# A change to a kernel

A Trainium2 kernel in raw Bass. Each change is traced through the code before it is run; then its result is given, and at the end why.

## The inputs

From the reference program:

~~~python
kernel_name = 'mk_sandwich_d2_jaxref_r8_ab87f9'
~~~

The reference program's inputs, by name, type and shape:

~~~text
L0_attn_hidden_states: float32 [2, 1024, 256]
L0_attn_W_qkv: float32 [256, 6144]
L0_attn_W_ab: float32 [256, 2080]
L0_attn_conv_w: float32 [6144, 4]
L0_attn_A_log: float32 [16]
L0_attn_dt_bias: float32 [16]
L0_attn_o_norm_w: float32 [128]
L0_attn_W_o: float32 [2048, 256]
L0_ffn_gate_w: int32 [1024, 256]
L0_ffn_gate_scale: float32 [1024]
L0_ffn_up_w: int32 [1024, 256]
L0_ffn_up_scale: float32 [1024]
L0_ffn_down_w: int32 [256, 1024]
L0_ffn_down_scale: float32 [256]
L1_attn_W_qkv: float32 [256, 768]
L1_attn_b_qkv: float32 [768]
L1_attn_W_dense: float32 [256, 256]
L1_attn_b_dense: float32 [256]
L1_ffn_w_router: float32 [256, 16]
L1_ffn_we1: float32 [16, 256, 128]
L1_ffn_we3: float32 [16, 256, 128]
L1_ffn_we2: float32 [16, 128, 256]
L1_ffn_ws1: float32 [256, 512]
L1_ffn_ws3: float32 [256, 512]
L1_ffn_ws2: float32 [512, 256]
~~~

## The kernel

This version passes the check below. Parts that the changes do not touch are left out, as marked.

~~~python
from contextlib import ExitStack
import numpy as np
import concourse.bass as bass
from concourse import mybir
F32 = mybir.dt.float32
BF16 = mybir.dt.bfloat16
I32 = mybir.dt.int32
ALU = mybir.AluOpType
ACT = mybir.ActivationFunctionType
AX = mybir.AxisListType
ds = bass.ds
P = 128
B, T, D = 2, 1024, 256
NC = T // P
# ... lines 15 to 31 left out
AH, AD = 16, 16
# ... lines 33 to 39 left out
class PerSlot:
    def __init__(self, sem, n, lead=1):
        self.sem, self.n, self.lead = sem, n, lead
    def after(self, s):
        return (s + self.lead + 1) * self.n
    def step(self, s, k):
        return (s + self.lead) * self.n + k
    def before(self, s):
        return (s + self.lead) * self.n
class Counter:
    def __init__(self, sem):
        self.sem, self.v = sem, 0
# ... lines 52 to 59 left out
    def sem(self, name, ctx=None):
        x = (ctx or self.ctx).enter_context(self.nc.semaphore(name))
        if ctx is not None:
            self.phase.append(x)
        return x
# ... lines 65 to 71 left out
def residual_and_norm(nc, tools, tag, bank, ident, half, X, Y, put, x_in=None, store=None, loads_ahead=None):
    DEPTH = 4
    AHEAD = 2
    with ExitStack() as ctx:
# ... lines 76 to 98 left out
        with nc.Block() as block:
# ... lines 100 to 112 left out
            def _(dve):
                if x_in is not None:
                    dve.wait_ge(x_loaded, 16 * B)
                if Y:
# ... lines 117 to 122 left out
                    nc.vector.tensor_scalar(rstd[:, :, :, 0], mv[:, :, :, 1], LN_EPS, None, ALU.add).then_inc(y_var, 1)
# ... lines 124 to 140 left out
                nc.vector.tensor_scalar(rstd2[:, :, :, 0], mv2[:, :, :, 1], LN_EPS, None, ALU.add).then_inc(x_var, 1)
# ... lines 142 to 149 left out
            def _(pool):
                if Y:
# ... lines 152 to 155 left out
                    for t in range(NC * B):
                        pool.wait_ge(y_normed, t + 1)
                        nc.gpsimd.tensor_tensor(X[:, t // B, t % B, :], X[:, t // B, t % B, :], yn[:, t // B, t % B, :],
                                                ALU.add).then_inc(x_added, 1)
# ... lines 160 to 188 left out
class BlockNorm:
# ... lines 190 to 201 left out
        sem = lambda name: tools.sem(tag + "_" + name, ctx)
# ... lines 203 to 206 left out
    def dve_stats_y(self, dve, n, made=None, quads=None):
# ... lines 208 to 218 left out
        nc.vector.tensor_scalar(self.rstd[:, 4 * n:4 * n + 4], self.mv[:, 4 * n:4 * n + 4, 1], LN_EPS, None, ALU.add).then_inc(self.y_var, 1)
# ... lines 220 to 228 left out
    def dve_stats_x(self, dve, n):
# ... lines 230 to 238 left out
        nc.vector.tensor_scalar(self.rstd2[:, 4 * n:4 * n + 4], self.mv2[:, 4 * n:4 * n + 4, 1], LN_EPS, None, ALU.add).then_inc(self.x_var, 1)
# ... lines 240 to 251 left out
    def pool_y(self, pool, n):
# ... lines 253 to 256 left out
        for j in range(4):
# ... lines 258 to 260 left out
            nc.gpsimd.tensor_tensor(self.X[:, c, b, :], self.X[:, c, b, :], self.yn[:, t % 2, :], ALU.add).then_inc(self.x_added, 1)
# ... lines 262 to 285 left out
def delta_rule(nc, tools, bank, cst, X, Xc, Acc, A_qkv, A_ab, A_conv, A_alog, A_dt, A_onorm, A_wo):
    ident, half, cumsum_mask, ones, ident16, causal16, level_masks = cst
    with ExitStack() as ctx:
        def sb(name, shape, dt=F32):
            return tools.sb("dr_" + name, shape, dt, ctx)
        def sem(name):
            return tools.sem("dr_" + name, ctx)
# ... lines 293 to 308 left out
        S = sb("S", [P, U, P])
# ... lines 310 to 330 left out
        with ExitStack() as ctx1, nc.Block() as block:
# ... lines 332 to 364 left out
            def _(pe):
                pe.wait_ge(ab_loaded, 64)
                for c in range(NC):
                    for b in range(B):
                        t = (c * B + b) * 2 * H
                        for k in range(KD):
                            last = nc.tensor.matmul(bank[0][:, t:t + 2 * H], Xc[:, c, k, b, HALO:CW], Wab[:, k, :],
                                                    start=(t == 0 and k == 0), stop=(k == KD - 1), skip_group_check=True)
# ... lines 373 to 404 left out
            def _(dve):
                nc.vector.tensor_tensor(sel[:], ident[:, 0:H], ident[:, H:2 * H], ALU.add).then_inc(sel_steps, 1)
                dve.wait_ge(sel_steps, 1)
                nc.vector.tensor_tensor(sel[:], sel[:], ident[:, 2 * H:3 * H], ALU.add).then_inc(sel_steps, 1)
# ... lines 409 to 415 left out
                nc.vector.tensor_tensor(z[:], ab[:, :, 0:H], dtb_all, ALU.add).then_inc(abs_steps, 1)
# ... lines 417 to 421 left out
                nc.vector.scalar_tensor_tensor(g_all[:], z[:], 0.0, absz[:], ALU.max, ALU.add).then_inc(g_steps, 1)
# ... lines 423 to 427 left out
                nc.vector.tensor_scalar(beta[:], beta[:], 1.0, None, ALU.add).then_inc(beta_steps, 1)
# ... lines 429 to 503 left out
        def per_slot(name, n, first):
            x = PerSlot(sem(name), n, lead=2)
            if first > -2:
                credited.append((x.sem, (first + 2) * n))
# ... lines 508 to 594 left out
        with nc.Block() as block:
            @block.sync
            def _(sp):
# ... lines 598 to 621 left out
                def inverse_to_memory(s):
                    sp.wait_ge(base_done.sem, base_done.step(s, 1))
# ... lines 624 to 636 left out
                def pair_of_heads(q, more):
                    for c in range(NC):
# ... lines 639 to 652 left out
                        if more and c == NC - 3:
                            for i in range(6):
                                sp.wait_ge(projected.sem, projected.step(s, i + 1))
                                settled()
                                sp.wait_ge(convolved.sem, convolved.step(s, i + 1))
# ... lines 658 to 671 left out
            def _(pool):
# ... lines 673 to 690 left out
                def base_case(s, first, last):
                    if first == 1:
                        pool.wait_ge(am_in.sem, am_in.before(s))
                        pool.wait_ge(x_out.sem, x_out.before(s))
                    for k in range(first, last):
                        n = BLK - 1 - k
                        prod = Dm[:, 0:k * n].rearrange("p (i j) -> p i j", j=n)
                        if k > 1:
                            pool.wait_ge(base_steps.sem, base_steps.step(s, 2 * (k - 1)))
# ... lines 700 to 702 left out
                        pool.wait_ge(base_steps.sem, base_steps.step(s, 2 * k - 1))
                        nc.gpsimd.tensor_tensor(Db[:, 0:k, k + 1:], Db[:, 0:k, k + 1:], prod, ALU.add).then_inc(base_steps.sem, 1)
                def base_out(s):
# ... lines 706 to 708 left out
                    pool.wait_ge(base_done.sem, base_done.step(s, 1))
# ... lines 710 to 738 left out
                def out_factors(s, c):
# ... lines 740 to 743 left out
                    pool.wait_ge(f_steps.sem, f_steps.step(s, 1))
                    nc.gpsimd.tensor_tensor(f2[:], f1[:], r, ALU.mult).then_inc(f_steps.sem, 1)
                    pool.wait_ge(f_steps.sem, f_steps.step(s, 2))
                    settled()
                    nc.gpsimd.tensor_scalar(f3[:], f2[:], 1.0 / DK, LN_EPS * DK, ALU.mult, ALU.add).then_inc(f_steps.sem, 1)
                    pool.wait_ge(f_steps.sem, f_steps.step(s, 3))
                    nc.gpsimd.tensor_tensor(f4[:], f3[:], half_u[:, 0:U], ALU.pow).then_inc(f_steps.sem, 1)
                    pool.wait_ge(f_steps.sem, f_steps.step(s, 4))
# ... lines 752 to 775 left out
            def _(act):
# ... lines 777 to 780 left out
                def first_tap(s, i, silu_done=None):
                    kind, hh = i // 2, i % 2
                    act.wait_ge(projected.sem, projected.step(s, i + 1))
# ... lines 784 to 787 left out
                def qk_to_silu(s, c):
                    act.wait_ge(convolved.sem, convolved.step(s - 1, 4))
# ... lines 790 to 846 left out
                def copy_level(s, c, l):
                    T, X = Tm[:, (c - 1) % 2], Xm[:, ring(c, -1)]
                    for gi in range(2):
                        act.wait_ge(tx_ready.sem, tx_ready.step(s, 2 * (l - FIRST) + gi + 1))
# ... lines 851 to 913 left out
            def _(dve):
                def convolve(s, i):
# ... lines 916 to 919 left out
                    for j in range(1, TAPS):
                        if j == 1:
                            dve.wait_ge(tapped.sem, tapped.step(s, i + 1))
                        else:
                            dve.wait_ge(taps.sem, taps.step(s, n + j - 1))
                        ins = nc.vector.scalar_tensor_tensor(out, src[:, :, j:j + P], cw[:, hh, kind, j:j + 1], out,
                                                             ALU.mult, ALU.add)
                        ins.then_inc((taps if j < TAPS - 1 else convolved).sem, 1)
                def right_sides(s, c):
# ... lines 929 to 931 left out
                    for u in range(U):
                        nc.vector.scalar_tensor_tensor(RHS[:, u, :], bank[5][:, u * P:(u + 1) * P], vecB[:, 0, u:u + 1],
                                                       Vn[:, ring(c, -2), u, :], ALU.mult, ALU.add).then_inc(rhs_ready.sem, 1)
# ... lines 935 to 955 left out
                def add_out(s, c):
                    dve.wait_ge(out_ready.sem, out_ready.after(s))
                    acc = Acc[:, (c - 2) % NC, :, :].rearrange("p b d -> p (b d)")
                    nc.vector.tensor_tensor(acc, acc, bank[7][:], ALU.add).then_inc(out_added.sem, 1)
                def copy_norms(s):
                    dve.wait_ge(ss_ready.sem, ss_ready.after(s))
                    dve.wait_ge(nk_ready.sem, nk_ready.before(s))
                    nc.vector.tensor_scalar(ss[:, U:2 * U], bank[3][:, ss_at], L2_EPS, None, ALU.add).then_inc(ss_copied.sem, 1)
                    dve.wait_ge(k_summed.sem, k_summed.after(s))
                    nc.vector.tensor_scalar(ss[:, 0:U], ssk[:], L2_EPS, None, ALU.add).then_inc(ss_copied.sem, 1)
# ... lines 966 to 971 left out
                def make_am(s, c):
# ... lines 973 to 975 left out
                    for u in range(U):
                        dve.wait_ge(kq_ready.sem, kq_ready.step(s, u // 2 + 1))
# ... lines 978 to 982 left out
                def mask_level(s, l):
                    for gi in range(2):
                        dve.wait_ge(at_ready.sem, at_ready.step(s, 2 * (l - FIRST) + gi + 1))
# ... lines 986 to 1037 left out
            def _(pe):
                def project(s, c, i, W_wait=None):
# ... lines 1040 to 1042 left out
                    if i == 0 and c > -2:
                        pe.wait_ge(convolved.sem, convolved.step(s - 1, 5))
                    elif i == 1 and c > -2:
                        pe.wait_ge(convolved.sem, convolved.before(s))
                    elif i > 1:
                        pe.wait_ge(convolved.sem, convolved.step(s, i - 1))
# ... lines 1049 to 1052 left out
                def project_gate(s, c, front, W_wait=None):
# ... lines 1054 to 1056 left out
                    for b in range(B):
                        for k in range(KD):
                            last = nc.tensor.matmul(bank[4][:, b * 2 * P:(b + 1) * 2 * P], Xc[:, (c - 2) % NC, k, b, HALO:CW],
                                                    Wg[:, k, :, :], start=(b == 0 and k == 0), stop=(k == KD - 1),
                                                    skip_group_check=True)
# ... lines 1062 to 1066 left out
                def sum_decays(s, c, hp):
                    pe.wait_ge(k_copied.sem, k_copied.after(s))
                    nc.tensor.matmul(bank[7][:], ident16[:], causal16[:], start=True, stop=False, skip_group_check=True)
                    for hh in range(2):
                        last = nc.tensor.matmul(bank[7][:].rearrange("p (b h n) -> p b h n", b=B, h=2)[:, :, hh, :],
                                                Sel[:, ds(2 * hp + hh, 1), :].rearrange("p a n -> p (a n)"),
                                                GT[:, (c + 1) % NC, :].rearrange("p (b n) -> p b n", b=B),
                                                start=False, stop=True, skip_group_check=True)
# ... lines 1075 to 1087 left out
                def sum_squares(s):
                    pe.wait_ge(q_squared.sem, q_squared.after(s))
                    pe.wait_ge(ss_copied.sem, ss_copied.before(s))
                    for u in range(U):
                        at = ss_at.start + u
                        last = nc.tensor.matmul(bank[3][:, at:at + 1], Qsq[:, u, :], ones[:, 0:1], start=True, stop=True)
# ... lines 1094 to 1127 left out
                def output(s, W_wait=None):
# ... lines 1129 to 1131 left out
                    for b in range(B):
                        for hh in range(2):
                            last = nc.tensor.matmul(bank[7][:, b * D:(b + 1) * D], ZT[:, 2 * b + hh, :], Wo[:, hh, :],
                                                    start=(b == 0 and hh == 0), stop=(hh == 1), skip_group_check=True)
# ... lines 1136 to 1138 left out
                def multiply_at(s, c, l):
                    A, T = AM[:, ring(c, -1), :, 0, :], Tm[:, (c - 1) % 2]
# ... lines 1141 to 1144 left out
                    for gi in range(2):
# ... lines 1146 to 1148 left out
                        if l > FIRST:
                            pe.wait_ge(tx_copied.sem, tx_copied.step(s, 2 * (l - FIRST - 1) + gi + 1))
                            settled()
                        for u in range(2):
# ... lines 1153 to 1157 left out
                            elif l == 5:
                                for r in (0, 64):
                                    last = nc.tensor.matmul(b[r + 32:r + 64, u * 32:(u + 1) * 32], A[r:r + 32, v, r + 32:r + 64],
                                                            T[r:r + 32, v, r:r + 32], start=True, stop=True, tile_position=(r, r + 32))
                            else:
                                last = nc.tensor.matmul(b[64:P, u * 64:(u + 1) * 64], A[0:64, v, 64:P], T[0:64, v, 0:64],
                                                        start=True, stop=True, tile_position=(0, 64))
                        last.then_inc(at_ready.sem, 1)
                def multiply_tx(s, c, l):
                    x = Xm[:, ring(c, -1)]
                    for gi in range(2):
                        b = bank[2 + gi]
                        pe.wait_ge(masked.sem, masked.step(s, 2 * (l - FIRST) + gi + 1))
                        if l > FIRST:
                            settled()
                        for u in range(2):
# ... lines 1174 to 1181 left out
                            elif l == 5:
                                nc.tensor.matmul(b[32:64, 128 + u * 32:128 + (u + 1) * 32], x[32:64, v, 32:64], W5[32:64, v, :],
                                                 start=True, stop=True, tile_position=(32, 32))
                                for r in (0, 64):
                                    last = nc.tensor.matmul(b[r:r + 32, 256 + u * 32:256 + (u + 1) * 32], W5[r + 32:r + 64, v, :],
                                                            x[r + 32:r + 64, v, r + 32:r + 64], start=True, stop=True,
                                                            tile_position=(r + 32, r))
                            else:
                                last = nc.tensor.matmul(b[0:64, 256 + u * 64:256 + (u + 1) * 64], W6[64:P, v, :], x[64:P, v, 64:P],
                                                        start=True, stop=True, tile_position=(64, 0))
# ... lines 1192 to 1245 left out
class FfnWeights:
# ... lines 1247 to 1275 left out
    def convert(self, engine, act, i):
        act.wait_ge(self.piece_loaded[i], 16)
        engine.tensor_scalar(self.Wf[:, i // 2, (i % 2) * FI:(i % 2 + 1) * FI], self.Wi[:, i % self.DEPTH, :], -128.0, None,
                             ALU.add).then_inc(self.made, 1)
class AttentionWeights:
    LOADED = 16 * (2 * KD + 3)
    def __init__(self, tools, ctx, first, A_wq, A_bq, A_cs, A_wv, A_bv):
        self.A = A_wq, A_bq, A_cs, A_wv, A_bv
        self.QP = tools.sb("at_QP", [P, 3, 2, KD, B, T], BF16, ctx)
        self.Wq = tools.sb("at_Wq", [P, KD, 4, D], F32, first)
        self.Wv = tools.sb("at_Wv", [P, KD, D], F32, first)
        self.bq = tools.sb("at_bq", [P, 4, KD], F32, first)
        self.cs = tools.sb("at_cs", [P, 2, T], F32, first)
        self.bv = tools.sb("at_bv", [P, D], F32, first)
        self.loaded = tools.sem("at_w_loaded", first)
# ... lines 1291 to 1298 left out
def ffn_to_queries(nc, tools, bank, ident, half, X, XT, Yt, sums, ffn, att, experts):
    IT = FI // P
    with ExitStack() as ctx:
        def sb(name, shape, dt=F32):
            return tools.sb("fq_" + name, shape, dt, ctx)
        def sem(name):
            return tools.sem("fq_" + name, ctx)
# ... lines 1306 to 1337 left out
        with nc.Block() as block:
# ... lines 1339 to 1486 left out
            def _(dve):
# ... lines 1488 to 1499 left out
                def rotate(n, i):
# ... lines 1501 to 1505 left out
                    for part, dst in ((0, QF), (1, Qs)):
                        tab = cs[:, part, n * 2 * P:(n + 1) * 2 * P].rearrange("p (a n) -> p a n", a=1).broadcast_to([P, B, 2 * P])
                        last = nc.vector.scalar_tensor_tensor(per_batch(dst[:, i % 2, :]), per_batch(bank[p + part][:]),
                                                              bq[:, 2 * a + part, m:m + 1], tab, ALU.add, ALU.mult)
                    last.then_inc(rotated, 1)
                    dve.wait_ge(rotated, k + 1)
                    nc.vector.tensor_tensor(QF[:, i % 2, :], QF[:, i % 2, :], Qs[:, i % 2, :], ALU.add).then_inc(summed, 1)
# ... lines 1513 to 1522 left out
                def add_values(n):
                    for j in range(4):
                        c, b = tile(n, j)
                        dve.wait_ge(v_ready, 4 * n + j + 1)
                        nc.vector.tensor_tensor(Yt[:, c, b, :], bank[4 + j % 2][:, 0:D], bv[:], ALU.add).then_inc(v_added, 1)
# ... lines 1528 to 1572 left out
                    if more:
                        n1.dve_apply_y(dve, r + 1)
                    take_rest(r - 1, 1)
                    rotate(r - 1, 2)
                    take_lo(r - 1, 1)
                    gated(r, 7)
                    if more:
                        n1.dve_stats_x(dve, r + 1)
                    take_rest(r - 1, 2)
                    rotate(r - 1, 3)
                    take_lo(r - 1, 2)
                    add_values(r - 1)
                    take_rest(r - 1, 3)
                    if more:
                        n1.dve_norm_x(dve, r + 1, n2.transposed, 4 * (r - 1) + 2)
                    take_lo(r - 1, 3)
                    scale_y(r)
                last = NBLK - 1
                n2.dve_stats_y(dve, last, y_scaled)
                n2.dve_apply_y(dve, last)
                n2.dve_stats_x(dve, last)
                n2.dve_norm_x(dve, last)
                for i in range(4):
                    rotate(last, i)
                    if i > 0:
                        take_lo(last, i - 1)
                    take_rest(last, i)
                add_values(last)
                take_lo(last, 3)
            @block.gpsimd
            def _(pool):
                n1.pool_y(pool, 0)
                n1.pool_x(pool, 0)
                n1.pool_y(pool, 1)
                n1.pool_x(pool, 1)
                for r in range(1, NBLK):
                    n2.pool_y(pool, r - 1)
                    n2.pool_x(pool, r - 1)
                    if r + 1 < NBLK:
                        n1.pool_y(pool, r + 1)
                        n1.pool_x(pool, r + 1)
                n2.pool_y(pool, NBLK - 1)
                n2.pool_x(pool, NBLK - 1)
        tools.clear()
def attend(nc, tools, PS, bank, ident16, causal16, diag16, XT, Yt, sums, weights):
    with ExitStack() as ctx:
        def sb(name, shape, dt=F32):
            return tools.sb("at_" + name, shape, dt, ctx)
        def sem(name):
            return tools.sem("at_" + name)
        TERMS = ((0, 0), (0, 1), (1, 0), (1, 1), (0, 2), (2, 0))
        MR = 3
        ROWS = MR + len(TERMS) * AD
        RQ = 3
        STRIP = 32
        QP = weights.QP
        V = Yt[:].rearrange("p c b (h d) -> p c b h d", d=AD)
        qs = sb("qs", [ROWS, RQ, B, T], BF16)
        ks = sb("ks", [ROWS, RQ, B, T], BF16)
        zrow = sb("zrow", [MR, T], BF16)
        mx = sb("mx", [P, B, NC])
        mrest = sb("mrest", [P, B, NC])
        mp = sb("mp", [P, MR, B, NC], BF16)
        Vu = sb("Vu", [P, 2, B, NC, STRIP])
        OT = sb("OT", [B * STRIP, 2, T])
        first = [kt * NC - kt * (kt - 1) // 2 for kt in range(4)] + [0, 26, 29, 31]
        PT = sb("PT", [P, B, 32, P])
        AOT = XT[:].rearrange("p k (b t) -> p k b t", b=B)
        pieces = [(kt, i, 4 - i % 4) for kt in range(NC) for i in sorted({kt} | {j for j in range(0, NC, 4) if j > kt})]
        NPC = len(pieces)
        heads_loaded = [sem(f"heads_loaded{i}") for i in range(RQ)]
        LOADS = B + 2 * len(TERMS)
        rows_set = sem("rows_set")
        scored = PerSlot(sem("scored"), B * NC, lead=0)
        maxed = PerSlot(sem("maxed"), B * NC, lead=0)
        max_split = PerSlot(sem("max_split"), 4, lead=0)
        max_turned = PerSlot(sem("max_turned"), 1, lead=0)
        max_copied = [PerSlot(sem(f"max_copied{b}"), 1, lead=0) for b in range(B)]
        scored_t = PerSlot(sem("scored_t"), B * NPC, lead=0)
        exped = PerSlot(sem("exped"), B * NPC, lead=0)
# ... lines 1653 to 1658 stand in the diff
            @block.sync
            def _(sp):
                def load_head(h):
                    loaded = heads_loaded[h % RQ]
                    if h >= RQ:
                        sp.wait_ge(scored_t.sem, scored_t.after(h - RQ))
                    r = (h % 8) * AD
                    for n, parts in enumerate(TERMS):
                        at = MR + n * AD
                        for a, dst in enumerate((qs, ks)):
                            sp.dma_start(dst[at:at + AD, h % RQ, :, :], QP[r:r + AD, parts[a], a, h // 8, :, :]).then_inc(loaded, 16)
                    if h == 0:
                        sp.wait_ge(rows_set, 1)
                    for b in range(B):
                        sp.dma_start(qs[0:MR, h % RQ, b, :], zrow[:]).then_inc(loaded, 16)
                def store_head(h):
                    out = stored[h % 2]
                    sp.wait_ge(kept.sem, kept.after(h))
                    r = (h % 8) * AD
                    for b in range(B):
                        o = b * STRIP
                        sp.dma_start(AOT[r:r + AD, h // 8, b, :], OT[o:o + AD, h % 2, :]).then_inc(out.sem, 16)
                        sp.dma_start(sums[r:r + AD, h // 8, b, :], OT[o + AD:o + 2 * AD, h % 2, :]).then_inc(out.sem, 16)
                for h in range(AH):
                    load_head(h)
                    if h >= RQ + 1:
                        store_head(h - RQ - 1)
                for h in range(AH - RQ - 1, AH):
                    store_head(h)
                for i in range(2):
                    sp.wait_ge(stored[i].sem, stored[i].after(AH // 2 - 1))
            @block.gpsimd
            def _(pool):
                nc.gpsimd.memset(zrow[:], 0.0).then_inc(rows_set, 1)
                nc.gpsimd.memset(ks[0:MR, 0, :, :], 1.0).then_inc(rows_set, 1)
                nc.gpsimd.memset(ks[0:MR, 1:RQ, :, :], 1.0).then_inc(rows_set, 1)
                nc.gpsimd.memset(Vu[:, :, :, :, AD:], 1.0).then_inc(rows_set, 1)
                for h in range(AH):
                    if h >= 2:
                        pool.wait_ge(pv_ready.sem, pv_ready.after(h - 2))
                    nc.gpsimd.tensor_copy(Vu[:, h % 2, :, :, 0:AD], V[:, :, :, h, :].rearrange("p c b d -> p b c d")).then_inc(v_staged.sem, 1)
            @block.tensor
            def _(pe):
                def score(s, i):
                    if i == 0:
                        pe.wait_ge(heads_loaded[s % RQ], 16 * LOADS * (s // RQ + 1))
                    for b in range(B):
                        if i == 0 and s > 0:
                            pe.wait_ge(max_copied[b].sem, max_copied[b].after(s - 1))
                        if i > 0:
                            pe.wait_ge(maxed.sem, maxed.step(s, B * (i - 1) + b + 1))
                        for g4 in range(i // 4 + 1):
                            cols = min(4, i + 1 - g4 * 4) * P
                            diag = g4 == i // 4
                            bk = bank[2 * b + g4]
                            last = nc.tensor.matmul(bk[:, 0:cols], qs[:, s % RQ, b, i * P:(i + 1) * P],
                                                    ks[:, s % RQ, b, g4 * 4 * P:g4 * 4 * P + cols], start=True, stop=not diag,
                                                    skip_group_check=True)
                            if diag:
                                last = nc.tensor.matmul(bk[:, cols - P:cols], ident16[:], diag16[:], start=False, stop=True,
                                                        skip_group_check=True)
                        last.then_inc(scored.sem, 1)
                def turn_max(s):
                    pe.wait_ge(max_split.sem, max_split.after(s))
                    for b in range(B):
                        for i in range(NC):
                            last = nc.tensor.matmul(bank[2 * b + i // 4][0:MR, (i % 4) * P:(i % 4 + 1) * P], mp[:, :, b, i], ident16[:],
                                                    start=True, stop=True)
                    last.then_inc(max_turned.sem, 1)
                def score_t(s, n):
                    kt, i, tiles = pieces[n]
                    for b in range(B):
                        if n == 0:
                            pe.wait_ge(max_copied[b].sem, max_copied[b].after(s))
                            if s > 0:
                                pe.wait_ge(exped.sem, exped.step(s - 1, B * (NPC - 1) + b + 1))
                        else:
                            pe.wait_ge(exped.sem, exped.step(s, B * (n - 1) + b + 1))
                        bk = bank[4 + b]
                        diag = i == kt
                        last = nc.tensor.matmul(bk[:, 0:tiles * P], ks[:, s % RQ, b, kt * P:(kt + 1) * P],
                                                qs[:, s % RQ, b, i * P:(i + tiles) * P], start=True, stop=not diag,
                                                skip_group_check=True)
                        if diag:
# ... lines 1743 to 1764 stand in the diff
                    score(0, i)
                turn_max(0)
                for s in range(AH):
                    before, more = s > 0, s + 1 < AH
                    score_t(s, 0)
# ... lines 1770 to 1782 stand in the diff
                    score_t(s, 4)
                    if before:
                        pv(s - 1, 7)
                    score_t(s, 5)
                    if more:
                        score(s + 1, 3)
                    score_t(s, 6)
                    if more:
                        score(s + 1, 4)
# ... lines 1792 to 1814 stand in the diff
                    for n, (kt, i, tiles) in enumerate(pieces):
                        at = first[kt] + i - kt
                        for b in range(B):
                            act.wait_ge(scored_t.sem, scored_t.step(s, B * n + b + 1))
                            nc.scalar.activation(PT[:, b, at:at + tiles, :], bank[4 + b][:, 0:tiles * P].rearrange("p (a n) -> p a n", n=P),
                                                 ACT.Exp, scale=AD ** -0.5).then_inc(exped.sem, 1)
                def copy_max(s, b):
                    act.wait_ge(max_turned.sem, max_turned.after(s))
                    nc.scalar.activation(qs[0:MR, s % RQ, b, :], PS[0:MR, 2 * b:2 * b + 2, :].rearrange("p a n -> p (a n)"), ACT.Copy
                                         ).then_inc(max_copied[b].sem, 1)
                copy_max(0, 1)
                for s in range(AH):
                    exps(s)
                    if s + 1 < AH:
                        copy_max(s + 1, 1)
            @block.vector
            def _(dve):
                def row_max(s, i):
                    for b in range(B):
                        dve.wait_ge(scored.sem, scored.step(s, B * i + b + 1))
                        nc.vector.reduce_max(mx[:, b, i:i + 1], PS[:, 2 * b:2 * b + 2, :].rearrange("p a n -> p (a n)")[:, 0:(i + 1) * P],
                                             axis=AX.X).then_inc(maxed.sem, 1)
                def split_max(s):
                    dve.wait_ge(maxed.sem, maxed.after(s))
                    if s > 0:
                        dve.wait_ge(max_turned.sem, max_turned.after(s - 1))
                    nc.vector.tensor_scalar(mp[:, 0], mx[:], -1.0, None, ALU.mult).then_inc(max_split.sem, 1)
                    dve.wait_ge(max_split.sem, max_split.step(s, 1))
                    nc.vector.scalar_tensor_tensor(mrest[:], mx[:], -1.0, mp[:, 0], ALU.mult, ALU.subtract).then_inc(max_split.sem, 1)
                    dve.wait_ge(max_split.sem, max_split.step(s, 2))
                    nc.vector.tensor_copy(mp[:, 1], mrest[:]).then_inc(max_split.sem, 1)
                    dve.wait_ge(max_split.sem, max_split.step(s, 3))
                    nc.vector.tensor_tensor(mp[:, 2], mrest[:], mp[:, 1], ALU.subtract).then_inc(max_split.sem, 1)
                def copy_max(s, b):
                    dve.wait_ge(max_turned.sem, max_turned.after(s))
                    nc.vector.tensor_copy(qs[0:MR, s % RQ, b, :], PS[0:MR, 2 * b:2 * b + 2, :].rearrange("p a n -> p (a n)")
                                          ).then_inc(max_copied[b].sem, 1)
                def keep_out(s):
# ... lines 1853 to 1859 stand in the diff
                        dve.wait_ge(stored[i].sem, stored[i].after(3))
                    nc.vector.reciprocal(sums[part], sums[part]).then_inc(inverted, 1)
                    dve.wait_ge(inverted, b + 1)
                    nc.vector.tensor_tensor(AOT[part], AOT[part], sums[part], ALU.mult)
                for i in range(NC):
                    row_max(0, i)
                split_max(0)
                copy_max(0, 0)
                for s in range(AH):
                    more = s + 1 < AH
                    for i in range(NC):
                        if more:
                            row_max(s + 1, i)
                        if i == 2 and s > 0:
                            keep_out(s - 1)
                    if s in (11, 12):
                        divide_first(s - 11)
                    if more:
                        split_max(s + 1)
                        copy_max(s + 1, 0)
                keep_out(AH - 1)
class ExpertWeights:
    NE = NSH + E
    GROUP = 4
    def __init__(self, tools, ctx, A_wr, A_tri, A_w1, A_w3, A_w2, A_wd, A_bd):
        self.A = A_wr, A_tri, A_w1, A_w3, A_w2, A_wd, A_bd
        self.first = [tools.sb(f"ex_W{i}_shared", [P, KD, NSH, EH], F32, ctx) for i in (1, 3)]
        self.first.append(tools.sb("ex_W2_shared", [P, NSH, D], F32, ctx))
        self.Wr = tools.sb("ex_Wr", [P, KD, E], F32, ctx)
        self.tri = tools.sb("ex_tri", [P, E, E], F32, ctx)
        self.Wdn = tools.sb("at_Wdn", [P, KD, D], F32, ctx)
        self.bd = tools.sb("at_bd", [P, D], F32, ctx)
        self.shared_loaded = tools.sem("ex_shared_loaded")
        self.group_loaded = [tools.sem(f"ex_group{i}_loaded") for i in range(E // self.GROUP)]
    def load_part(self, sp, tiles, lo, hi, loaded):
        A_wr, A_tri, A_w1, A_w3, A_w2, A_wd, A_bd = self.A
        for tile_, A_w in ((tiles[0], A_w1), (tiles[1], A_w3)):
            for k in range(KD):
                sp.dma_start(tile_[:, k], A_w[lo:hi, k * P:(k + 1) * P, :].rearrange("e p h -> p e h")).then_inc(loaded, 16)
        sp.dma_start(tiles[2], A_w2[lo:hi].rearrange("e p d -> p e d")).then_inc(loaded, 16)
    def load_shared(self, sp):
        A_wr, A_tri, A_w1, A_w3, A_w2, A_wd, A_bd = self.A
        for k in range(KD):
            sp.dma_start(self.Wdn[:, k, :], A_wd[k * P:(k + 1) * P, :]).then_inc(self.shared_loaded, 16)
        sp.dma_start(self.bd[:], A_bd.partition_broadcast(P)).then_inc(self.shared_loaded, 16)
        sp.dma_start(self.Wr[:], A_wr.rearrange("(k p) e -> p k e", p=P)).then_inc(self.shared_loaded, 16)
        sp.dma_start(self.tri[:].rearrange("p e f -> p (e f)"), A_tri.partition_broadcast(P)).then_inc(self.shared_loaded, 16)
        self.load_part(sp, [w[:] for w in self.first], 0, NSH, self.shared_loaded)
    SHARED = 16 * (KD + 3 + 2 * KD + 1)
    def room(self, tools, ctx):
        self.rest = [tools.sb(f"ex_W{i}", [P, KD, E, EH], F32, ctx) for i in (1, 3)] + [tools.sb("ex_W2", [P, E, D], F32, ctx)]
    def load_group(self, sp, g):
        lo, hi = g * self.GROUP, (g + 1) * self.GROUP
        self.load_part(sp, [self.rest[0][:, :, lo:hi, :], self.rest[1][:, :, lo:hi, :], self.rest[2][:, lo:hi, :]], NSH + lo, NSH + hi,
                       self.group_loaded[g])
    GROUP_LOADED = 16 * (2 * KD + 1)
    def up(self, i, k, e):
        return self.first[i][:, k, e, :] if e < NSH else self.rest[i][:, k, e - NSH, :]
    def down(self, e):
        return self.first[2][:, e, :] if e < NSH else self.rest[2][:, e - NSH, :]
def dense_to_output(nc, tools, bank, ident, half, X, XT, Yt, sums, out, weights):
    NE = weights.NE
    TE = 4 * E
    RING_CW = 4
    with ExitStack() as ctx:
        def sb(name, shape, dt=F32):
            return tools.sb("do_" + name, shape, dt, ctx)
        def sem(name):
            return tools.sem("do_" + name)
        weights.room(tools, ctx)
        sg = sb("sg", [P, 2, 4 * P])
        gT = sb("gT", [P, 2, 4 * P])
        cwB = sb("cwB", [P, RING_CW, 4 * P])
        lgT = sb("lgT", [E, 4 * P])
        mx = sb("mx", [P, 4, 1])
        pr = sb("pr", [P, 4, E])
        den = sb("den", [P, 4, 1])
        above = sb("above", [P, 4, E, E])
        equal = sb("equal", [P, 4, E, E])
        rank = sb("rank", [P, 4, E, 1])
# ... lines 1940 to 1958 left out
        exped = sem("exped")
# ... lines 1960 to 1973 left out
        with nc.Block() as block:
# ... lines 1975 to 2003 left out
            def _(pe):
# ... lines 2005 to 2051 left out
                def down(n, e):
# ... lines 2053 to 2056 left out
                    for j in range(4):
                        last = nc.tensor.matmul(bank[4 + j // 2][:, (j % 2) * D:(j % 2 + 1) * D], gT[:, e % 2, j * P:(j + 1) * P],
                                                weights.down(e), start=(e == 0 and j % 2 == 0), stop=(e == NE - 1), skip_group_check=True)
# ... lines 2060 to 2084 left out
            def _(act):
# ... lines 2086 to 2094 left out
                def exp_router(n):
                    act.wait_ge(steps, 9 * n + 2)
                    nc.scalar.activation(pr[:], pr[:], ACT.Exp).then_inc(exped, 1)
# ... lines 2098 to 2126 left out
            def _(dve):
# ... lines 2128 to 2132 left out
                def add_bias(n):
                    for j in range(4):
                        c, b = tile(n, j)
                        dve.wait_ge(d_ready, 4 * n + j + 1)
                        nc.vector.tensor_tensor(Yt[:, c, b, :], bank[6 + j % 2][:, 0:D], weights.bd[:], ALU.add).then_inc(d_added, 1)
# ... lines 2138 to 2147 left out
                def route_probs(n):
                    dve.wait_ge(exped, n + 1)
                    nc.vector.tensor_reduce(den[:, :, 0], pr[:], AX.X, ALU.add).then_inc(steps, 1)
# ... lines 2151 to 2162 left out
                def route_ties(n):
# ... lines 2164 to 2168 left out
                    nc.vector.tensor_tensor(above[:], above[:], equal[:], ALU.add).then_inc(steps, 1)
                def route_weights(n):
                    dve.wait_ge(steps, 9 * n + 8)
                    nc.vector.tensor_reduce(rank[:, :, :, 0], above[:], AX.X, ALU.add).then_inc(steps, 1)
# ... lines 2173 to 2178 left out
                    w(nc.vector.tensor_reduce(den[:, :, 0], cw[:], AX.X, ALU.add), 3)
# ... lines 2180 to 2217 left out
                for n in range(NBLK):
                    more = n + 1 < NBLK
                    for e in range(2 if n == 0 else 0, NE):
# ... lines 2221 to 2225 left out
                        if not more:
                            continue
# ... lines 2228 to 2268 left out
def two_layers(nc, A, out):
    with ExitStack() as ctx:
        tools = Tools(nc, ctx)
        PS = ctx.enter_context(nc.psum_tensor("PS", [P, 8, 512], F32))
        bank = [PS[:, i, :] for i in range(8)]
# ... lines 2274 to 2287 left out
        with nc.Block() as block:
            @block.sync
            def _(sp):
                at = 0
                for t, n in ((ident, P), (cumsum_mask, P), (level_masks, 64 * (LEVELS - 1)), (causal, U * P)):
                    dst = t[:].rearrange("p a n -> p (a n)") if t is level_masks else t[:]
                    sp.dma_start(dst, A["masks"][:, at:at + n]).then_inc(consts_loaded, 16)
                    at += n if t is not cumsum_mask else 3 * P
# ... lines 2296 to 2324 left out
        with ExitStack() as c1:
# ... lines 2326 to 2328 left out
            with ExitStack() as c3:
                first = ExitStack()
                attention_weights = AttentionWeights(tools, c3, first, A["at_wq"], A["at_bq"], A["at_cs"], A["at_wv"], A["at_bv"])
                ffn_weights = FfnWeights(tools, first, A["gate_w"], A["gate_s"], A["up_w"], A["up_s"], A["down_w"], A["down_s"])
                ffn_to_queries(nc, tools, bank, ident, half, X, XT, Yt, sums, ffn_weights, attention_weights, expert_weights)
                first.close()
                attend(nc, tools, PS, bank, ident16, causal16, diag16, XT, Yt, sums, attention_weights)
            dense_to_output(nc, tools, bank, ident, half, X, XT, Yt, sums, out, expert_weights)
def constants():
    i = np.arange(P)
    r, c = i[:, None], i[None, :]
    parts = [r == c, r <= c]
    level0 = (r == c) | ((r // 2 == c // 2) & (r > c))
    parts += [level0, level0.T]
    for l in range(1, LEVELS):
        n = 1 << l
        first = i[(i // n) % 2 == 0]
        cc = first[None, :]
        parts.append((r == cc) | ((r // (2 * n) == cc // (2 * n)) & ((r // n) % 2 == 1)))
    masks = np.concatenate([p.astype(np.float32) for p in parts] + [np.where(r > c, np.float32(NEG), np.float32(0))] * U, axis=1)
# ... lines 2349 to 2358 left out
def lay_out(a):
# ... lines 2360 to 2363 left out
    w = a["L1_attn_W_qkv"].reshape(D, AH, 3, AD)
    bias = a["L1_attn_b_qkv"].reshape(AH, 3, AD)
    wq = np.stack([w[:, :, 0, :], w[:, :, 0, partner], w[:, :, 1, :], w[:, :, 1, partner]]).reshape(4, D, AH * AD)
    bq = np.stack([bias[:, 0, :], bias[:, 0, partner], bias[:, 1, :], bias[:, 1, partner]]).reshape(4, KD, P).transpose(2, 0, 1)
    quarters = lambda s: s.reshape(D, NSH, EH).transpose(1, 0, 2)
    return {
# ... lines 2370 to 2375 left out
        "at_wq": wq, "at_bq": bq, "at_cs": cs, "at_wv": w[:, :, 2, :].reshape(D, AH * AD), "at_bv": bias[:, 2, :].reshape(-1),
# ... lines 2377 to 2396 left out
~~~

## The check

Each version is built for the chip and then run in the instruction-level simulator with its race detector on. The run must end, and the outputs must be finite and agree with the reference within bounds. A version can fail by a data race, a semaphore race, a deadlock, NaN or inf, wrong values, a read of memory that it has not written, or a refusal by the build. The simulator fills memory that was never written with NaN and refuses most reads of bytes that still belong to an earlier tile. The race detector takes semaphore waits and drains, with what follows from them, as order. Queue order serves between TensorE's matmuls and transposes, except in the row-tile case below; on another engine it does not order a compute instruction's write after an earlier compute instruction's read, whatever the distance. It also counts as data races, when nothing orders them, two engines on one PSUM bank and 32-partition quadrant, reads included; two matmuls from different row tiles of one tiling mode into one bank and quadrant; and two Pool instructions in which different Q7 cores both read or both write the same 16 partitions, the cores being counted from each operand's start partition. A wait on an engine's compute instruction covers its earlier compute instructions. Most reads of SBUF or PSUM bytes last written under another tensor's name are refused, padding included.

## Change 1, to the kernel above

~~~diff
--- before.py
+++ after.py
@@ -1653,6 +1653,7 @@
         pv_ready = PerSlot(sem("pv_ready"), 1, lead=0)
         v_staged = PerSlot(sem("v_staged"), 1, lead=0)
         kept = PerSlot(sem("kept"), 1, lead=0)
+        even_kept = PerSlot(sem("even_kept"), 1, lead=0)
         stored = [PerSlot(sem(f"stored{i}"), 2 * B * 16, lead=0) for i in range(2)]
         inverted = sem("inverted")
         with nc.Block() as block:
@@ -1743,22 +1744,27 @@
                             last = nc.tensor.matmul(bk[:, 0:P], ident16[:], causal16[:, 0:P], start=False, stop=True,
                                                     skip_group_check=True)
                         last.then_inc(scored_t.sem, 1)
-                def pv(s, kt):
-                    if kt == 0:
+                def pv(s, *kts):
+                    if 0 in kts:
                         pe.wait_ge(v_staged.sem, v_staged.after(s))
                         if s > 0:
                             pe.wait_ge(kept.sem, kept.after(s - 1))
-                    for n, (k, i, tiles) in enumerate(pieces):
-                        if k != kt:
-                            continue
-                        at = first[kt] + i - kt
-                        for b in range(B):
-                            pe.wait_ge(exped.sem, exped.step(s, B * n + b + 1))
-                            last = nc.tensor.matmul(bank[6 + i // 4][b * STRIP:(b + 1) * STRIP, (i % 4) * P:(i % 4 + tiles) * P],
-                                                    Vu[:, s % 2, b, kt, :], PT[:, b, at:at + tiles, :].rearrange("p a n -> p (a n)"),
-                                                    start=(kt == 0), stop=(i + tiles == kt // 4 * 4 + 4 and kt % 4 == 3),
-                                                    skip_group_check=True, tile_position=(0, b * STRIP))
-                    if kt == NC - 1:
+                    for g4 in range(2):
+                        for kt in kts:
+                            for n, (k, i, tiles) in enumerate(pieces):
+                                if k != kt or i // 4 != g4:
+                                    continue
+                                parts = [(i, tiles, kt % 2)] if kt != 4 else [(4, 2, 0), (6, 2, 1)]
+                                for b in range(B):
+                                    pe.wait_ge(exped.sem, exped.step(s, B * n + b + 1))
+                                    for i0, m, side in parts:
+                                        at = first[kt] + i0 - kt
+                                        o = (side * B + b) * STRIP
+                                        last = nc.tensor.matmul(bank[6 + g4][o:o + STRIP, (i0 % 4) * P:(i0 % 4 + m) * P],
+                                                                Vu[:, s % 2, b, kt, :], PT[:, b, at:at + m, :].rearrange("p a n -> p (a n)"),
+                                                                start=(kt < 2), stop=(i0 + m == 4 * g4 + 4 and kt % 4 > 1),
+                                                                skip_group_check=True, tile_position=(0, o))
+                    if NC - 1 in kts:
                         last.then_inc(pv_ready.sem, 1)
                 pe.wait_ge(rows_set, 4)
                 for i in range(NC):
@@ -1770,13 +1776,11 @@
                     if more:
                         score(s + 1, 0)
                     if before:
-                        pv(s - 1, 5)
+                        pv(s - 1, 5, 6)
                     score_t(s, 1)
                     if more:
                         score(s + 1, 1)
                     score_t(s, 2)
-                    if before:
-                        pv(s - 1, 6)
                     score_t(s, 3)
                     if more:
                         score(s + 1, 2)
@@ -1792,23 +1796,21 @@
                     score_t(s, 7)
                     if more:
                         score(s + 1, 5)
-                    pv(s, 0)
                     score_t(s, 8)
                     if more:
                         score(s + 1, 6)
-                    pv(s, 1)
+                    pv(s, 0, 1)
                     score_t(s, 9)
                     if more:
                         score(s + 1, 7)
-                    pv(s, 2)
                     score_t(s, 10)
-                    pv(s, 3)
+                    pv(s, 2, 3)
                     score_t(s, 11)
                     if more:
                         turn_max(s + 1)
                     pv(s, 4)
-                for kt in range(5, NC):
-                    pv(AH - 1, kt)
+                pv(AH - 1, 5, 6)
+                pv(AH - 1, 7)
             @block.scalar
             def _(act):
                 def exps(s):
@@ -1853,7 +1855,10 @@
                     dve.wait_ge(pv_ready.sem, pv_ready.after(s))
                     if s >= 2:
                         dve.wait_ge(stored[s % 2].sem, stored[s % 2].after(s // 2 - 1))
-                    nc.vector.tensor_copy(OT[:, s % 2, :], PS[0:B * STRIP, 6:8, :].rearrange("p a n -> p (a n)")).then_inc(kept.sem, 1)
+                    even, odd = [PS[o:o + B * STRIP, 6:8, :].rearrange("p a n -> p (a n)") for o in (0, B * STRIP)]
+                    nc.vector.tensor_copy(OT[:, s % 2, :], even).then_inc(even_kept.sem, 1)
+                    dve.wait_ge(even_kept.sem, even_kept.after(s))
+                    nc.vector.tensor_tensor(OT[:, s % 2, P:], OT[:, s % 2, P:], odd[:, P:], ALU.add).then_inc(kept.sem, 1)
                 def divide_first(b):
                     part = (slice(None), 0, b, slice(0, 2 * P))
                     for i in range(2):
~~~

### Trace

1. The diff, hunk by hunk.
 - Hunk 1 adds the semaphore `even_kept` (PerSlot, n=1, lead=0).
 - Hunk 2 rewrites `pv`. It takes several `kts`, loops over `g4`, and gives odd `kt` a second accumulator at partitions 64..127 of banks 6 and 7. `kt == 4` is split in two.
 - Hunk 3 makes `pv(s - 1, 5, 6)` one call before `score_t(s, 1)` and removes `pv(s - 1, 6)` after `score_t(s, 2)`.
 - Hunk 4 removes `pv(s, 0)` between `score_t(s, 7)` and `score_t(s, 8)`. It issues `pv(s, 0, 1)` after `score_t(s, 8)` and `pv(s, 2, 3)` after `score_t(s, 10)`. The tail becomes `pv(AH - 1, 5, 6)` and `pv(AH - 1, 7)`.
 - Hunk 5 makes `keep_out` copy the even half to `OT`, wait on `even_kept`, and add the odd half from column P on.

2. The numbers of `pieces`. kt 0 gives n=0 (i 0, 4 tiles) and n=1 (i 4, 4). kt 1 gives n=2 (1, 3) and n=3 (4, 4). kt 2 gives n=4 (2, 2) and n=5 (4, 4). kt 3 gives n=6 (3, 1) and n=7 (4, 4). kt 4 gives n=8 (4, 4), kt 5 n=9 (5, 3), kt 6 n=10 (6, 2), kt 7 n=11 (7, 1). NPC is 12. `first` is [0, 8, 15, 21, 0, 26, 29, 31]. The slots of `PT` are 0..7 for kt 0, 8..14 for kt 1, 15..20 for kt 2, 21..25 for kt 3, 0..3 for kt 4, 26..28 for kt 5, 29..30 for kt 6, and 31 for kt 7. There are 36 tiles in 32 slots, so n=8 reuses the four slots of n=0.

3. `even_kept`: does the new wait always come true? `even_kept.after(s)` is s+1, and one increment per `keep_out` precedes it on the same engine. It closes at once, with no other increment of that semaphore.

4. Accumulation flags in the new layout. With side 0, kt 0 starts columns 0..511 of bank 6 in quadrants 0 and 1. With side 1, kt 1 starts columns 128..511 in quadrants 2 and 3. In bank 7 both start the full width. The Trainium skill's PSUM page says a start clears bits over bank × written quadrants; each b and side has its own quadrant, and each gets one start per bank, so no partial sum is lost. kt 2 adds on side 0 and kt 3 on side 1. In bank 7, kt 4 adds tiles 4,5 on side 0 and 6,7 on side 1, with `at` 0 and 2. kt 5 goes to side 1, kt 6 to side 0, kt 7 to side 1. Every key tile kt is added exactly once to each query tile from kt on.

5. Do all four positions belong to one row tile? `tile_position=(0, o)` with o in 0, 32, 64, 96 and K=128 keeps row 0 throughout and changes only the column tile. `Vu` gives 32 columns. There is no row-tile conflict.

6. `keep_out`: `odd` is `PS[64:128, 6:8, :]`. Columns 0..127 of bank 6 on side 1 are never written, and `odd[:, P:]` leaves them out. The `tensor_tensor` has one SBUF and one PSUM input, fp32, with 896 columns each. `kept` is incremented by the later instruction, so `pv(s+1, 0, 1)`, which waits for `kept.after(s)`, comes after both reads of banks 6 and 7. `even_kept` orders the read of `OT` after the copy. This hunk holds.

7. Can the reordered PE stream wait on itself? `pv(s, 0, 1)` waits for `exped` up to n=3 and `kept.after(s-1)`. That `keep_out` follows `row_max(s+1, 2)` on DVE and needs `pv(s-1, 7)`, which PE issued after `score_t(s, 4)`. `pv(s, 2, 3)` needs n=7, which `score_t(s, 8)` already waited for. `pv(s-1, 5, 6)` needs n=10 of the previous head. No cycle appears.

8. What protects slots 0..3 of `PT`, which are written twice per head? The writer is ACT, and its only wait in `exps` is
`act.wait_ge(scored_t.sem, scored_t.step(s, B * n + b + 1))`.
There is no wait on a `pv` semaphore. Before the change, PE ran `score_t(s, 7)`, `score(s+1, 5)`, `pv(s, 0)`, `score_t(s, 8)`. For head 0, n=8, b=0, ACT waits for `scored_t` ≥ 17. That increment comes from a matmul issued after `pv(0, 0)`. The Trainium skill's TensorE page says matmuls start and end in program order, so the wait covered the reads of slots 0..3.

9. The same place after the change. PE runs `score_t(0, 7)`, `score(1, 5)`, `score_t(0, 8)`, `score(1, 6)`, `pv(0, 0, 1)`. The increments of `scored_t` to 17 and 18 now come before the matmuls that read `PT[:, b, 0:4, :]` for n=0. ACT, past 17, writes `PT[:, 0, 0:4, :]` with the exponentials of kt 4, queries 4..7. Does anything make ACT wait for `pv(0, 0, 1)`? `bank[4]` is freed by `exped`, not by `pv`, and ACT's earlier work for n=0..7 depends only on `scored_t`. Nothing does.

10. Does the other direction give order, namely `pv` after the second write? `pv(0, 0, 1)` with g4=0, kt=0 waits for `exped.step(0, 1)` for b=0 and 2 for b=1, which are met by the first write. `score_t(0, 8)` itself waited for `exped` 15 and 16. `score(1, 6)` waits for `maxed` values fed by DVE, which do not depend on `exped` 17 or 18. So the read by PE and the write by ACT are unordered both ways, for each b and every head. If ACT is faster, the sums for keys 0..127 use kt 4's probabilities; if slower, the values come out right. It is a race either way.

11. The other slots. kt 0's n=1 uses slots 4..7, rewritten only in head s+1 after `score_t(s+1, 1)`, behind `pv(s, 0, 1)`. kt 5 and 6 are read by `pv(s, 5, 6)`, before `score_t(s+1, 1)`, well before n=9. kt 4's read in `pv(s, 4)` precedes `score_t(s+1, 0)`. kt 7's read precedes n=11 of the next head. `Vu` is freed by `pv_ready`, still incremented at kt 7. Only slots 0..3 lose their order.

12. Weighing. The layout, flags and `keep_out` are sound. The moved `pv(s, 0)` loses the implicit ordering that `score_t(s, 8)` gave against the reuse of `PT` slots 0..3. The detector meets this in head 0 on any schedule; wrong values would be only its consequence. The forecast is a data race on `PT` between the `pv` matmuls and ACT's exponentials.

Verdict before the run: it fails with a data race (chance of passing: 3 in 100).

### Result

The version failed with a data race.

~~~text
RaceCondition: Single-core race (core 0)
READ(at_PT) without proper synchronization with prior op WRITE(at_PT) which is Activation instruction #3020, but this READ is only synchronized with Activation instructions through #3019.
Prior Instruction I-12207 : ACT Activation wait:S[at_scored_t]>=17 out=[dt.float32@at_PT_set:[[8192, 128], [1, 512]]] in=[dt.float32@PS_set+2048:[[4096, 128], [1, 512]], 0, 0.25, 0] func=ActivationFunctionType.Exp  update:S[at_exped]++1
Current Instruction I-9272 :  PE Matmult wait:S[at_exped]>=1 out=[dt.float32@PS_set+3072:[[4096, 32], [1, 512]]] in=[dt.float32@at_PT_set:[[8192, 128], [1, 512]], dt.float32@at_Vu_set:[[1024, 128], [1, 32]]] start_tensor_calc=True stop_tensor_calc=False tile_size=(128, 32) tile_position=(0, 0) 
~~~

## Trying a fix

Steps 8 to 10 found it. ACT #3020, waiting `at_scored_t`>=17, writes `PT` for head 0, n=8, b=0; the PE read waiting `at_exped`>=1 is kt 0's n=0. Moving `pv(s, 0, 1)` back before `score_t(s, 8)` restores the order and keeps the pair.

~~~diff
--- before.py
+++ after.py
@@ -1797,8 +1797,8 @@
                     if more:
                         score(s + 1, 5)
+                    pv(s, 0, 1)
                     score_t(s, 8)
                     if more:
                         score(s + 1, 6)
-                    pv(s, 0, 1)
                     score_t(s, 9)
                     if more:
~~~

`scored_t` 17 and 18 now come from matmuls issued after every read of slots 0..3. The pair needs `exped` only up to n=3, which `score_t(s, 4)` already waited for, and `kept` of head s-1, whose `pv(s - 1, 7)` and `score(s + 1, 2)` are issued earlier, so no cycle arises. The risk left is a fault hidden until now, in `keep_out` or in the early `stop` of kt 2 and 3 in bank 7; both look harmless. Chance of passing: 90 in 100.

The patched version passed the check.

The pass confirms the cure: the kt 0 reads again precede the increments that let ACT overwrite them; the patched version was not run on a chip. Of the change it gives up only the later place of `pv(s, 0, 1)`, behind `score_t(s, 8)` and `score(s + 1, 6)`. The forecast's "every read of slots 0..3" is too wide: `pv(s, 4)` reads kt 4's values there afterwards. `keep_out` and the `stop` flags were not tested alone.

## Why change 1 failed

A wait protects a buffer's reuse only if the old read comes before the increment that it waits for. Matmuls complete in program order, so the old place of `pv(s, 0)` gave that order without a wait of its own.

A chip would be exposed too: the Trainium skill's architecture page calls unsynchronised access a real hazard. ACT could replace kt 0's probabilities with kt 4's (not run).

The trace in hindsight. The forecast of a data race was right. Step 8 found the order that the `scored_t` wait used to carry, step 9 showed that the wait now opens ahead of the read, and step 10 excluded order in the other direction; all three hold. The patched version keeps the two-sided accumulation, the `kt == 4` split and the two-step `keep_out`, and its pass agrees with steps 3 to 6 as far as the simulator checks them, and with step 7 except for the late place of `pv(s, 0, 1)`, which it does not have.

To carry over. When a reader of a reused buffer is moved later in an engine's stream, find which increment its old place preceded. If the overwriting engine waits only on that increment and the new place of the reader comes after it, the move removes the protection even though no wait was deleted, unless other waits order the two.
